# Token mixing, then paged sliding-window attention with QK norm and rotary

A Trainium2 kernel in raw Bass, and a series of changes to it. Each change is traced through the code, then its result is given.

Five engine streams run in one Block and are ordered only by semaphores, with most buffers cut from one ARENA tensor whose columns are reused from phase to phase. The first phase mixes tokens with per-sequence weights (`layer0`), projects keys and values, rotates the keys on the vector engine, normalises them, and stores the new rows to HBM. The vector engine also works out which new token wins each cache slot (`win_idx`); old blocks and new rows are merged in the order 2, 0, 1 by `merge_k` on the scalar engine and `merge_v` on the vector engine, while the queries are projected and rotated in eight chunks. The last phase walks 32 query tiles as a software pipeline: the pool gathers cached and updated blocks, the vector engine turns and masks, the scalar engine takes exponentials, and the tensor engine scores, attends and projects.

## The inputs

The reference program's inputs, by name, type and shape:

~~~text
x: float32 [128, 32, 256]
itok_B_1_198: int32 [128]
itok_Bx257_0_4111: int32 [128, 257]
itok_B_37_3939: int32 [128]
L0_cond_weights: float32 [200, 32, 32]
L1_cond_Wq: float32 [256, 256]
L1_cond_Wk: float32 [128, 256]
L1_cond_Wv: float32 [128, 256]
L1_cond_Wo: float32 [256, 256]
L1_cond_q_norm_scale: float32 [32]
L1_cond_k_norm_scale: float32 [32]
L1_cond_k_blocks: float32 [4112, 4, 16, 32]
L1_cond_v_blocks: float32 [4112, 4, 16, 32]
~~~

## The kernel

This version passes the check below. Parts that the changes do not touch are left out, as marked.

~~~python
import numpy as np
import concourse.bass as bass
from concourse import mybir
from contextlib import ExitStack
F32 = mybir.dt.float32
I32 = mybir.dt.int32
ALU = mybir.AluOpType
ACT = mybir.ActivationFunctionType
AX = mybir.AxisListType
P = 128
B, T, D = 128, 32, 256
H, G, HD = 8, 4, 32
H2 = H // G
HALF = HD // 2
BLOCK, WINDOW = 16, 128
NBLK = 257
CACHE = 16 * NBLK
CONDS = 200
EPS = 1e-6
THETA = 10000.0
SCALE = 256.0 ** (-0.5)
BW = G * BLOCK * HD
TOK = G * HD
TPS = P // T
NT = B // TPS
NG = NT // 2
SLOTS = 11
PADDED = 16
BACK = WINDOW // BLOCK
WR = 3
KEYS = SLOTS * BLOCK
CH = KEYS // 2
NW = WR * B
SPREAD = (0, 2, 1)
ORDER = (2, 0, 1)
SKIP = 65536.0
BIG = float(2.0 ** 100)
HUGE = 3.0e38
TWO_PI_A, TWO_PI_B = 6.28125, 0.0019350051879882812
TWO_PI_C = float(2 * np.pi - TWO_PI_A - TWO_PI_B)
ROUND = float(1.5 * 2 ** 23)
PI_IN = 3.1415925
def constants():
# ... lines 44 to 46 left out
    row = lambda a: np.tile(np.asarray(a, np.float64).reshape(1, -1), (P, 1))
# ... lines 48 to 72 left out
def build(nc, at, x, cond, table, kv_lens, l0_w, wq, wk, wv, wo, q_scale, k_scale, k_blocks, v_blocks, consts, out):
    with ExitStack() as ctx:
        def sb(name, cols, dt=F32):
            return ctx.enter_context(nc.sbuf_tensor(name, [P, cols], dt))
        def sem(name):
            return ctx.enter_context(nc.semaphore(name))
        l0_rows = nc.dram_tensor("l0_rows", (B, T * HD), F32, kind="Internal").ap()
        new_kv = nc.dram_tensor("new_kv", (B * T, 2 * TOK), F32, kind="Internal").ap()
        upd = [nc.dram_tensor(n, (NW, BW), F32, kind="Internal").ap() for n in ("updated_k", "updated_v")]
        X = sb("x_res", NT * D)
        Q = sb("q_rows", NT * D)
        CST = sb("consts", consts.shape[1])
        WO_T = sb("wo_t", H2 * D)
        WQ_T = sb("wq_t", 2 * D)[:, :]
        RSTD_Q = sb("rstd_q", NT * H)
        ROWS = sb("rows", 512)[:, :]
        small = sb("small", 520)
        ints = sb("ints", 120, I32)
        ARENA = sb("arena", 31744)
        def c(name, a=0, b=None):
            s, n = at[name]
            return CST[:, s + a:s + (n if b is None else b)]
# ... lines 95 to 118 left out
        def region(s, n):
            return ARENA[:, s:s + n]
        BASE = [[region(4096 * j + 2048 * kv, BW) for kv in range(2)] for j in range(WR)]
        W_RAW = region(8192, 1536).rearrange("p (o d) -> p o d", d=D)
        TBL_I = ARENA[:, 9728:9728 + NBLK].bitcast(I32)
        TBL = region(9728 + NBLK, NBLK)
        ANG = [region(10242 + 512 * i, NT * HALF) for i in range(3)]
        R0 = 12288
        MERGE = [region(R0 + 4096 * j, BLOCK * 2 * TOK) for j in range(WR)]
        ROW = region(R0, NT * 2 * TOK).rearrange("p (j c) -> p j c", c=2 * TOK)
        A1 = R0 + 8192
        L0_W = region(A1, NT * HD).rearrange("p (j d) -> p j d", d=HD)
        W_DIAG = [region(A1 + 1024 + P * i, P) for i in range(8)]
        W_DIAG4 = [region(A1 + 1024 + 512 * i, 512).rearrange("p (j s d) -> p j s d", j=4, s=TPS) for i in range(2)]
        W_KV = region(A1 + 2048, 2 * D).rearrange("p (c n) -> p c n", c=2)
        X1S = [region(A1 + 2560 + D * i, D) for i in range(2)]
        X1T = [region(A1 + 3072 + D * i, D) for i in range(2)]
        SQ, TA, TB = (region(24576 + 1024 * i, 1024) for i in range(3))
        DIAG = SQ[:, 0:512]
        JUNK = [region(25600 + 2 * B * i, 2 * B) for i in range(8)]
        TABS = [region(27648 + 1024 * i, NT * HD).rearrange("p (j d) -> p j d", d=HD) for i in range(4)]
        COS_Q, SIN_Q, COS_K, SIN_K = TABS
        SS_K, SD_K = RSTD_Q[:, 0:NT * G], RSTD_Q[:, NT * G:2 * NT * G]
        def spare(at_, n):
            return Q[:, T * HD + at_:T * HD + at_ + n]
        MATCHES = spare(0, SLOTS * NW)
        CAND = spare(0, BLOCK * 2 * B).rearrange("p (o j b) -> p o j b", j=2, b=B)
        COVERS = spare(4224, BLOCK * B).rearrange("p (o b) -> p o b", b=B)
        EQ = spare(4224, WR * NW)
        SAME = [region(25600 + NW * i, NW) for i in range(2)]
        SAME_W = [region(25600 + NW * (2 + i), NW) for i in range(2)]
        LHS = [region(25600 + 4 * NW + P * i, P) for i in range(2)]
        CODE = spare(4224 + 2048, WR * B)
        XQS = sb("xq_now", D)[:, :]
        XQT = [sb(f"xq_turned{i}", D)[:, :] for i in range(2)]
        KG = [region(8192, BW), region(20480, BW)]
        VG = [region(10240, BW), region(22528, BW)]
        KT = [region(12288, BW), region(4096, BW)]
        VT = [region(14336, BW), region(6144, BW)]
        PR = [region(H * KEYS * i, H * KEYS).rearrange("p (h k) -> p h k", k=KEYS) for i in range(2)]
        PT = [region(16384 + 2048 * i, 2048) for i in range(2)]
        QD = [region(24576 + 1024 * i, 1024).rearrange("p (h n) -> p h n", n=P) for i in range(2)]
        VR = [region(26624 + 1024 * i, 1024) for i in range(2)]
        AT = [region(28672 + D * i, D) for i in range(2)]
        R32 = [region(29184 + D * i, D) for i in range(2)]
        Y = [region(29696 + D * i, D) for i in range(2)]
        QS = [region(30208 + D * i, D) for i in range(2)]
        RB = region(30720, D)
        MASK = [region(30976 + KEYS * i, KEYS) for i in range(2)]
        LOWER = region(31328, KEYS)
        NMAX = [region(31504 + H * i, H) for i in range(2)]
        SUMS = [region(31520 + H * i, H) for i in range(2)]
        PS = [ctx.enter_context(nc.psum_tensor(f"bank{i}", [P, 512], F32)) for i in range(8)]
        S_BANK = ((0, 1, 2, 0), (1, 2, 0, 1))
        S_AGO = ((2, 2, 5, 3), (3, 3, 3, 3))
        O_PS, R_PS, Y_PS = PS[6][:, 0:D], PS[7][:, 0:D], PS[7][:, D:2 * D]
# ... lines 175 to 206 left out
        KC, KN = 4, NT // 4
        QC, QN = 8, NT // 8
# ... lines 209 to 214 left out
        def lay(copy, merge, base, kv, done, *more):
            copy(merge.rearrange("p (o c) -> p o c", o=BLOCK)[:, :, TOK * kv:TOK * (kv + 1)]
                 .rearrange("p o (g d) -> p g o d", g=G),
                 base[kv].rearrange("p (g o d) -> p g o d", g=G, o=BLOCK), *more).then_inc(done, 1)
        def lay_back(copy, base, merge, kv, done, *more):
            copy(base[kv].rearrange("p (g o d) -> p g o d", g=G, o=BLOCK),
                 merge.rearrange("p (o c) -> p o c", o=BLOCK)[:, :, TOK * kv:TOK * (kv + 1)]
                 .rearrange("p o (g d) -> p g o d", g=G), *more).then_inc(done, 1)
        def scale_keys(engine, n, done):
            k4 = ROW[:, KN * n:KN * (n + 1), 0:TOK].rearrange("p j (g d) -> p j g d", d=HD)
            engine.tensor_tensor(k4, k4, SD_K[:, HD * n:HD * (n + 1)].rearrange("p (j g) -> p j g", g=G)
                                 .unsqueeze(3).to_broadcast([P, KN, G, HD]), ALU.mult).then_inc(done, 1)
        block = ctx.enter_context(nc.Block())
        @block.sync
        def _(sp):
            sp.dma_start(kv_i, kv_lens.rearrange("(b o) -> b o", o=1)).then_inc(ints_in, 16)
            sp.dma_start(TBL_I, table).then_inc(ints_in, 16)
            sp.dma_start(CST[:, :], consts).then_inc(consts_in, 16)
            sp.dma_start(W_RAW[:, 0:2, :], wq.rearrange("(o p) d -> p o d", p=P)).then_inc(w_in, 16)
            sp.dma_start(W_RAW[:, 2, :], wk).then_inc(w_in, 16)
            sp.dma_start(W_RAW[:, 3, :], wv).then_inc(w_in, 16)
            sp.wait_ge(l0_got, 16)
            sp.dma_start(l0_rows, Q[:, 0:T * HD]).then_inc(l0_kept, 16)
            sp.dma_start(qk_gain[:, 0:HD], q_scale.rearrange("(o d) -> o d", o=1).to_broadcast([P, HD])).then_inc(gain_in, 16)
            sp.dma_start(qk_gain[:, 2 * HD:3 * HD], k_scale.rearrange("(o d) -> o d", o=1).to_broadcast([P, HD])).then_inc(gain_in, 16)
            for o in range(2):
                for e in range(H2):
                    sp.dma_start(W_RAW[:, 4 + o, P * e:P * (e + 1)].rearrange("p (g d) -> p g d", d=HD),
                                 wo[P * o:P * (o + 1), :].rearrange("p (g e d) -> p e g d", e=H2, d=HD)[:, e]).then_inc(w_in, 16)
            x_tiles = x.rearrange("(j s) c t -> (s c) j t", s=TPS)
            for n in range(4):
                if n == 1:
                    sp.wait_ge(l0_kept, 16)
                    sp.dma_start(L0_W, l0_rows.rearrange("(j s) (c d) -> (s c) j d", s=TPS, d=HD)).then_inc(l0_in, 16)
                sp.dma_start(x3[:, 8 * n:8 * n + 8, :], x_tiles[:, 8 * n:8 * n + 8, :]).then_inc(x_in if n else x_first_in, 16)
            new_rows = new_kv.rearrange("(j p) c -> p j c", p=P)
            def store_new(n, a, b):
                sp.dma_start(new_rows[:, KN * n:KN * (n + 1), a:b], ROW[:, KN * n:KN * (n + 1), a:b]).then_inc(kv_stored, 16)
            for n in range(KC):
                sp.wait_ge(kv_kept, KN * (n + 1))
                store_new(n, TOK, 2 * TOK)
            for n in range(KC):
                if n < 2:
                    sp.wait_ge(k_scaled_pool, n + 1)
                else:
                    sp.wait_ge(k_scaled, n - 1)
                store_new(n, 0, TOK)
            for i, j in enumerate(ORDER):
                sp.wait_ge(merged_k, i + 1)
                sp.dma_start(upd[0][P * j:P * (j + 1), :], BASE[j][0]).then_inc(upd_k_stored[j], 16)
                sp.wait_ge(merged_v, i + 1)
                sp.dma_start(upd[1][P * j:P * (j + 1), :], BASE[j][1]).then_inc(upd_v_stored[j], 16)
            out_tiles = out.rearrange("(j s) c t -> j (s c) t", s=TPS)
            with sp.Fori(0, NG) as g:
                for b2 in range(2):
                    sp.wait_ge(y_set, 2 * g + b2 + 1)
                    sp.dma_start(out_tiles[bass.ds(2 * g + b2, 1)].rearrange("o p t -> p (o t)"),
                                 Y[b2]).then_inc(y_sent[b2], 16)
            for b2 in range(2):
                sp.wait_ge(y_sent[b2], 16 * NG)
        @block.gpsimd
        def _(pool):
            steps = [0]
            def link(ins):
                steps[0] += 1
                ins.then_inc(pool_step, 1)
                pool.wait_ge(pool_step, steps[0])
# ... lines 282 to 299 left out
            def table_q(n):
                pool.tensor_tensor(*table_parts(COS_Q, SIN_Q, 0)[n], ALU.mult).then_inc(tables_q, 1)
# ... lines 302 to 335 left out
            for n in range(2):
                scale_keys(pool, n, k_scaled_pool)
            def gather_cache(g, buf, got, cache):
                pool.indirect_dma_start(buf[g % 2], None, cache.rearrange("n g o d -> n (g o d)"),
                                        bass.IndirectOffsetOnAxis(idx_cache[:, g:g + 1], 0),
                                        bounds_check=CACHE - 1, oob_is_err=False).then_inc(got[g % 2], 16)
            keys, values = (KG, k_in, k_blocks, upd[0]), (VG, v_in, v_blocks, upd[1])
            pool.wait_ge(win_set, 1)
            pool.wait_ge(kv_stored, 16 * 2 * KC)
            for i, j in enumerate(ORDER):
                if i:
# ... lines 347 to 354 left out
                if i == 1:
                    pool.wait_ge(idx_set, 2)
                    pool.wait_ge(upd_k_stored[ORDER[0]], 16)
                    pool.wait_ge(upd_v_stored[ORDER[0]], 16)
                    for g in range(2):
                        gather_cache(g, *keys[:3])
                        gather_cache(g, *values[:3])
            def gather_new(g, buf, got, new):
                pool.wait_ge(got[g % 2], 32 * (g // 2) + 16)
                pool.indirect_dma_start(buf[g % 2], None, new,
                                        bass.IndirectOffsetOnAxis(idx_upd[:, g:g + 1], 0),
                                        bounds_check=NW - 1, oob_is_err=False).then_inc(got[g % 2], 16)
            def gather(g, buf, got, cache, new):
                gather_cache(g, buf, got, cache)
                gather_new(g, buf, got, new)
            def scale_q(n):
                pool.tensor_tensor(QS[n % 2].rearrange("p (h d) -> p h d", d=HD),
                                   q3[:, n, :].rearrange("p (h d) -> p h d", d=HD),
                                   RSTD_Q[:, H * n:H * (n + 1)].unsqueeze(2).to_broadcast([P, H, HD]),
                                   ALU.mult).then_inc(q_scaled, 1)
            pool.wait_ge(q_rstd, QC)
            scale_q(0)
            scale_q(1)
            for g in range(2):
                for what, stored in ((keys, upd_k_stored), (values, upd_v_stored)):
                    if g == 0:
                        for j in range(WR):
                            pool.wait_ge(stored[j], 16)
                    gather_new(g, what[0], what[1], what[3])
            for n in range(NT):
                if n >= 2:
                    pool.wait_ge(qd_set, n - 1)
                    scale_q(n)
                if n // 2 + 2 < NG:
                    if n % 2 == 0:
                        pool.wait_ge(kt_set, n + 2)
                        gather(n // 2 + 2, *keys)
                    else:
                        pool.wait_ge(vt_set, n + 1)
                        gather(n // 2 + 2, *values)
        @block.vector
        def _(dve):
            steps = [0]
            def link(ins):
                steps[0] += 1
                ins.then_inc(dve_step, 1)
                dve.wait_ge(dve_step, steps[0])
            dve.wait_ge(ints_in, 32)
            link(dve.tensor_scalar(a_i, kv_i, 4, None, ALU.arith_shift_right))
            dve.tensor_copy(kv_f, kv_i).then_inc(dve_step, 1)
            dve.tensor_copy(TBL, TBL_I).then_inc(dve_step, 1)
            steps[0] += 2
            link(dve.tensor_copy(a_f, a_i))
            dve.wait_ge(consts_in, 16)
            dve.tensor_scalar(by_tile[:, 0:NT], c("in_tile"), kv_f, None, ALU.mult).then_inc(spread_rhs, 1)
            dve.tensor_scalar(by_tile[:, NT:2 * NT], c("in_tile"), a_f, None, ALU.mult).then_inc(spread_rhs, 1)
            link(dve.scalar_tensor_tensor(r_f, a_f, -float(BLOCK), kv_f, ALU.mult, ALU.add))
            link(dve.tensor_scalar(slot_no, c("slot"), a_f, -float(BACK), ALU.add, ALU.add))
            link(dve.tensor_scalar(slot_no, slot_no, 0.0, float(NBLK - 1), ALU.max, ALU.min))
            link(dve.memset(blk, SKIP))
            for s in range(SLOTS):
                dve.scalar_tensor_tensor(MATCHES[:, NBLK * s:NBLK * (s + 1)], c("column"), slot_no[:, s:s + 1], TBL,
                                         ALU.is_equal, ALU.mult, accum_out=blk[:, s:s + 1]).then_inc(dve_step, 1)
            steps[0] += SLOTS
            dve.wait_ge(dve_step, steps[0])
            for j in range(WR):
                dve.tensor_scalar(DIAG[:, B * j:B * (j + 1)], c("ident"), blk[:, BACK + SPREAD[j]:BACK + SPREAD[j] + 1], None,
                                  ALU.mult).then_inc(diag_set, 1)
            dve.tensor_scalar(DIAG[:, NW:NW + B], c("ident"), r_f, None, ALU.mult).then_inc(diag_set, 1)
            dve.tensor_copy(base_idx, blk[:, BACK:BACK + WR]).then_inc(base_set, 1)
            dve.wait_ge(spread_ps, 1)
            link(dve.tensor_scalar(pos, PS[6][:, 0:NT], c("t"), None, ALU.add))
            link(dve.scalar_tensor_tensor(hi, PS[6][:, NT:2 * NT], -float(BLOCK), pos, ALU.mult, ALU.add))
# ... lines 428 to 455 left out
            dve.tensor_tensor(COVERS, c("off").unsqueeze(2).to_broadcast(per_off),
                              r_row.unsqueeze(1).to_broadcast(per_off), ALU.is_ge).then_inc(dve_step, 1)
            steps[0] += 1
            link(dve.tensor_tensor(codes[0], c("first_code"), r_row, ALU.subtract))
            for j in (1, 2):
                dve.tensor_scalar(codes[j], codes[0], float(BLOCK * j), None, ALU.add).then_inc(dve_step, 1)
            steps[0] += 2
            dve.wait_ge(dve_step, steps[0])
            dve.tensor_tensor(CAND[:, :, 0, :], COVERS, codes[0].unsqueeze(1).to_broadcast(per_off), ALU.mult).then_inc(dve_step, 1)
            steps[0] += 1
            link(dve.scalar_tensor_tensor(CAND[:, :, 1, :], COVERS, 0.0, codes[2].unsqueeze(1).to_broadcast(per_off),
                                          ALU.is_equal, ALU.mult))
            for j in range(WR):
                dve.tensor_scalar(EQ[:, NW * j:NW * (j + 1)], ROWS[:, 0:NW], blk[:, BACK + j:BACK + j + 1], None,
                                  ALU.is_equal).then_inc(dve_step, 1)
            steps[0] += WR
            dve.wait_ge(dve_step, steps[0])
            first = steps[0]
            def last_writer(n, same, codes_, to):
                if n >= len(JUNK):
                    dve.wait_ge(dve_step, first + n - len(JUNK) + 1)
                dve.tensor_tensor_reduce(out=JUNK[n % len(JUNK)][:, 0:codes_.shape[-1]], in0=same, in1=codes_, scale=1.0,
                                         scalar=0.0, op0=ALU.mult, op1=ALU.max, accum_out=to).then_inc(dve_step, 1)
            for j in range(WR):
                for o in range(BLOCK):
# ... lines 481 to 483 left out
                last_writer(WR * BLOCK + j, EQ[:, NW * j + 2 * B:NW * (j + 1)], codes[1], won_whole[:, j:j + 1])
            steps[0] = first + WR * (BLOCK + 1)
            dve.wait_ge(dve_step, steps[0])
            won3 = won.rearrange("p (j o) -> p j o", o=BLOCK)
            link(dve.tensor_tensor(won3, won3, won_whole.unsqueeze(2).to_broadcast([P, WR, BLOCK]), ALU.max))
            nobody = JUNK[0][:, 0:WR * BLOCK]
            link(dve.tensor_scalar(nobody, won, 0.0, SKIP, ALU.is_equal, ALU.mult))
            link(dve.tensor_tensor(won3, won3, c("off").unsqueeze(1).to_broadcast([P, WR, BLOCK]), ALU.add))
            dve.scalar_tensor_tensor(win_idx, won, -float(BLOCK + 1), nobody, ALU.add, ALU.add).then_inc(win_set, 1)
            dve.wait_ge(win_set, 1)
            for n in range(KC):
                tiles = slice(KN * n, KN * (n + 1))
                k4 = ROW[:, tiles, 0:TOK].rearrange("p j (g d) -> p j g d", d=HD)
                ta, tb = (a.rearrange("p (j g d) -> p j g d", g=G, d=HD) for a in (TA, TB))
                dve.wait_ge(kv_kept, KN * (n + 1))
                dve.tensor_tensor(ta, k4, COS_K[:, tiles, :].unsqueeze(2).to_broadcast([P, KN, G, HD]),
                                  ALU.mult).then_inc(dve_step, 1)
                for half in range(2):
                    dve.tensor_tensor(tb[:, :, :, HALF * half:HALF * (half + 1)],
                                      k4[:, :, :, HALF * (1 - half):HALF * (2 - half)],
                                      SIN_K[:, tiles, HALF * half:HALF * (half + 1)].unsqueeze(2)
                                      .to_broadcast([P, KN, G, HALF]), ALU.mult).then_inc(dve_step, 1)
                steps[0] += 3
                dve.wait_ge(k_squared, n + 1)
                dve.tensor_reduce(SS_K[:, HD * n:HD * (n + 1)], SQ.rearrange("p (h d) -> p h d", d=HD), AX.X,
                                  ALU.add).then_inc(k_summed, 1)
                if n == KC - 1:
                    dve.wait_ge(k_root, 1)
                    dve.reciprocal(SD_K[:, 0:HD * n], SD_K[:, 0:HD * n]).then_inc(k_inverted, 1)
                dve.wait_ge(dve_step, steps[0])
                link(dve.tensor_tensor(k4, ta, tb, ALU.add))
            dve.wait_ge(k_inverted, 1)
            scale_keys(dve, 2, k_scaled)
            dve.wait_ge(k_root, 2)
            dve.reciprocal(SD_K[:, HD * 3:], SD_K[:, HD * 3:]).then_inc(k_inverted, 1)
            dve.wait_ge(k_inverted, 2)
            scale_keys(dve, 3, k_scaled)
            for s in range(SLOTS):
                same = SAME[s % len(SAME)]
                link(dve.tensor_scalar(same, ROWS[:, 0:NW], blk[:, s:s + 1], None, ALU.is_equal))
                dve.tensor_tensor_reduce(out=SAME_W[s % len(SAME)], in0=same, in1=c("writer"), scale=1.0, scalar=0.0,
                                         op0=ALU.mult, op1=ALU.max, accum_out=match[:, s:s + 1]).then_inc(dve_step, 1)
                steps[0] += 1
            dve.wait_ge(dve_step, steps[0])
            link(dve.tensor_scalar(miss, match, 0.0, SKIP, ALU.is_gt, ALU.mult))
            link(dve.tensor_tensor(blk[:, 0:SLOTS], blk[:, 0:SLOTS], miss, ALU.add))
            lhs = [a.rearrange("p (s k) -> p s k", k=PADDED) for a in LHS]
            place = c("seq_of_slot").unsqueeze(2).to_broadcast([P, 8, PADDED])
            link(dve.tensor_tensor(lhs[0], blk.unsqueeze(1).to_broadcast([P, 8, PADDED]), place, ALU.mult))
            link(dve.tensor_scalar(miss, match, 0.0, SKIP, ALU.is_equal, ALU.mult))
            link(dve.scalar_tensor_tensor(blk[:, 0:SLOTS], match, -1.0, miss, ALU.add, ALU.add))
            dve.tensor_tensor(lhs[1], blk.unsqueeze(1).to_broadcast([P, 8, PADDED]), place, ALU.mult).then_inc(lhs_set, 1)
            dve.wait_ge(idx_ps, 1)
            dve.tensor_copy(idx_cache, PS[6][:, 0:NG]).then_inc(idx_set, 1)
            dve.tensor_copy(idx_upd, PS[6][:, NG:2 * NG]).then_inc(idx_set, 1)
            unit = dve.alloc_register("units_scored")
            dve.reg_mov(unit, 0)
            def spread_q(n, b2):
                dve.wait_ge(q_scaled, n + 1)
                for rg in range(TPS):
                    ins = dve.transpose(QD[b2][T * rg:T * (rg + 1), :, T * rg:T * (rg + 1)],
                                        QS[b2][T * rg:T * (rg + 1), :].rearrange("p (h d) -> p h d", d=HD))
                ins.then_inc(qd_set, 1)
            def mask_lower(n):
                dve.tensor_scalar(LOWER, c("neg_dist"), lo[:, bass.ds(n, 1)], 0.0, ALU.add, ALU.max).then_inc(mask_set, 1)
            def mask(n, b2):
                dve.wait_ge(mask_set, 2 * n + 1)
                dve.scalar_tensor_tensor(MASK[b2], c("dist"), hi[:, bass.ds(n, 1)], LOWER, ALU.subtract, ALU.max).then_inc(mask_set, 1)
            base = steps[0]
            def rotate_q(n):
                tiles = bass.ds(QN * n, QN)
                qt = q3[:, tiles, :].rearrange("p j (h d) -> p j h d", d=HD)
                ta, tb = (a.rearrange("p (j h d) -> p j h d", j=QN, h=H) for a in (TA, TB))
                wide = [P, QN, H, HD]
                dve.wait_ge(q_squared, n + 1)
                dve.tensor_reduce(ss, SQ.rearrange("p (h d) -> p h d", d=HD), AX.X, ALU.add).then_inc(q_summed, 1)
                dve.tensor_tensor(ta, qt, COS_Q[:, tiles, :].unsqueeze(2).to_broadcast(wide), ALU.mult).then_inc(dve_step, 1)
                for half in range(2):
                    dve.tensor_tensor(tb[:, :, :, HALF * half:HALF * (half + 1)],
                                      qt[:, :, :, HALF * (1 - half):HALF * (2 - half)],
                                      SIN_Q[:, tiles, HALF * half:HALF * (half + 1)].unsqueeze(2).to_broadcast([P, QN, H, HALF]),
                                      ALU.mult).then_inc(dve_step, 1)
                dve.wait_ge(dve_step, base + 4 * n + 3)
                dve.tensor_tensor(qt, ta, tb, ALU.add).then_inc(dve_step, 1)
                dve.wait_ge(q_root, n + 1)
                dve.reciprocal(RSTD_Q[:, bass.ds(QN * H * n, QN * H)], sd).then_inc(q_rstd, 1)
                dve.wait_ge(dve_step, base + 4 * n + 4)
            dve.wait_ge(tables_q, 4)
            dve.wait_ge(kv_stored, 16 * 2 * KC)
            for j in ORDER[1:]:
                dve.wait_ge(base_in[j], 32)
                lay(dve.tensor_copy, MERGE[j], BASE[j], 1, laid_v)
            def merge_v(j):
                dve.wait_ge(won_in[j], 16 * BLOCK)
                lay_back(dve.tensor_copy, BASE[j], MERGE[j], 1, merged_v)
            for (a, b), j in zip(((0, 3), (3, 6), (6, QC)), ORDER):
                with dve.Fori(a, b) as n:
                    rotate_q(n)
                if b == QC:
                    steps[0] = base + 4 * QC
                    for b2 in range(2):
                        link(dve.memset(QD[b2], 0.0))
                    mask_lower(0)
                    mask(0, 0)
                    spread_q(0, 0)
                merge_v(j)
            def turn(buf, turned, got, done, g, p, half):
                dve.wait_ge(got[p], 16 * (g - p) + 32)
                cols = slice(BW // 2 * half, BW // 2 * (half + 1))
                dve.transpose(turned[p][:, cols].rearrange("p (g k o) -> p g o k", g=G // 2, o=BLOCK),
                              buf[p][:, cols].rearrange("p (g o d) -> p g o d", g=G // 2, d=HD)).then_inc(done, 1)
            def lower(n, b2, g):
                dve.wait_ge(mask_set, 2 * n + 2)
# ... lines 597 to 599 left out
                for h2 in range(H2):
                    h = H2 * g + h2
                    dve.tensor_tensor_reduce(out=PR[b2][:, h, :], in0=PS[S_BANK[b2][g]][:, KEYS * h2:KEYS * (h2 + 1)],
                                             in1=MASK[b2], scale=1.0, scalar=HUGE, op0=ALU.add, op1=ALU.min,
                                             accum_out=NMAX[b2][:, h:h + 1]).then_inc(masked, 1)
            def invert(n, b2):
                dve.wait_ge(probs, 8 * n + 8)
                dve.reciprocal(SUMS[b2], SUMS[b2]).then_inc(inverted, 1)
# ... lines 608 to 621 left out
            def stage(n, m, i):
                b2, p, loop = m % 2, m // 2 % 2, not isinstance(n, int)
                new, prev, old = loop or n < NT, loop or 1 <= n <= NT, loop or 2 <= n < NT + 2
                g = 2 * i + p
                more = loop or (g + 1 < NG if new else False)
                if new:
                    lower(n, b2, 0)
                if loop or n >= 3:
                    sent = 16 * (g - 2 if b2 == 0 else g - 1)
                    add_res(n - 3, 1 - b2, sent if loop or n >= 5 else None)
                if loop or n + 1 < NT:
                    mask_lower(n + 1)
                    spread_q(n + 1, 1 - b2)
                if new:
                    lower(n, b2, 1)
                if prev:
                    invert(n - 1, 1 - b2)
                if loop or n + 1 < NT:
                    mask(n + 1, 1 - b2)
                if prev:
                    repeat_r(n - 1, 1 - b2)
                turn_args = ((KG, KT, k_in, kt_set), (VG, VT, v_in, vt_set))[b2]
                if more:
                    turn(*turn_args, g + 1, 1 - p, 0)
                if new:
                    lower(n, b2, 2)
                if old:
                    scale_o(n - 2, b2)
                if new:
                    lower(n, b2, 3)
                if more:
                    turn(*turn_args, g + 1, 1 - p, 1)
# ... lines 654 to 658 left out
                    for half in range(2):
                        turn(VG, VT, v_in, vt_set, 0, 0, half)
            with dve.Fori(1, NT // 4 - 1) as i:
                for m in range(4):
                    stage(4 * i + m, m, i)
            for n in range(NT - 4, NT + 3):
                stage(n, n % 4, n // 4)
        @block.scalar
        def _(act):
            for half in range(2):
                act.wait_ge(turned, half + 1)
                act.activation(WQ_T[:, D * half:D * (half + 1)], PS[half][:, 0:D], ACT.Copy).then_inc(kept_w, 1)
                act.activation(W_KV[:, half, :], PS[half][:, D:2 * D], ACT.Copy).then_inc(kept_w, 1)
            act.wait_ge(turned, 3)
            act.activation(WO_T[:, :], PS[2][:, :], ACT.Copy).then_inc(kept_w, 1)
            act.wait_ge(rows_ps, 1)
            act.activation(ROWS, PS[7][:, :], ACT.Copy).then_inc(rows_set, 1)
            act.wait_ge(angles, 1)
            act.activation(ANG[1], ANG[0], ACT.Sin).then_inc(sines, 1)
            act.activation(ANG[2], ANG[0], ACT.Sin, scale=0.5).then_inc(sines, 1)
            def stage_x1(j, slot):
                act.wait_ge(l0_done, j + 1)
                act.activation(X1S[slot], PS[slot][:, 0:D], ACT.Copy).then_inc(x1s_set, 1)
            def keep_x1(j, slot):
                act.activation(X[:, bass.ds(D * j, D)], PS[slot][:, 0:D], ACT.Copy).then_inc(x1_kept, 1)
            def turned_x1(j, slot):
                act.wait_ge(x1_turned, j + 1)
                act.activation(X1T[slot], PS[2 + slot][:, 0:D], ACT.Copy).then_inc(x1t_set, 1)
            def keep_kv(j, slot):
                act.wait_ge(kv_done, j + 1)
                act.activation(ROW[:, bass.ds(j, 1), :].rearrange("p o c -> p (o c)"), PS[4 + slot][:, 0:D],
                               ACT.Copy).then_inc(kv_kept, 1)
            def tiles8(k):
                for u in range(8):
                    j, slot = 8 * k + u, u % 2
                    static = isinstance(k, int)
                    turned_x1(j, slot)
                    if not static or j + 1 < NT:
                        stage_x1(j + 1, 1 - slot)
                        keep_x1(j + 1, 1 - slot)
                    if not static or j:
                        keep_kv(j - 1, 1 - slot)
# ... lines 701 to 706 left out
            keep_kv(NT - 1, 1)
            act.wait_ge(k_summed, KC - 1)
            act.wait_ge(kv_kept, NT)
            act.activation(SQ.rearrange("p (j c) -> p j c", c=TOK), ROW[:, KN * (KC - 1):NT, 0:TOK],
                           ACT.Square).then_inc(k_squared, 1)
            act.activation(SD_K[:, 0:HD * (KC - 1)], SS_K[:, 0:HD * (KC - 1)], ACT.Sqrt, bias=c("eps"),
                           scale=1.0 / HD).then_inc(k_root, 1)
            act.wait_ge(k_summed, KC)
            act.activation(SD_K[:, HD * (KC - 1):], SS_K[:, HD * (KC - 1):], ACT.Sqrt, bias=c("eps"),
# ... lines 716 to 722 left out
            def turned_xq(j, slot):
                act.wait_ge(xq_turned, j + 1)
                act.activation(XQT[slot], PS[2 + slot][:, 0:D], ACT.Copy).then_inc(xqt_set, 1)
            def keep_q(j, slot):
                act.wait_ge(q_done, j + 1)
                act.activation(Q[:, bass.ds(D * j, D)], PS[4 + slot][:, 0:D], ACT.Copy).then_inc(q_kept, 1)
            def root_q(n):
                act.wait_ge(q_summed, n + 1)
                act.activation(sd, ss, ACT.Sqrt, bias=c("eps"), scale=1.0 / HD).then_inc(q_root, 1)
            def chunk_q(n):
                static = isinstance(n, int)
                for u in range(QN):
                    j, slot = QN * n + u, u % 2
                    turned_xq(j, slot)
                    if not static or j + 1 < NT:
                        stage_xq(j + 1)
                    if not static or j:
                        keep_q(j - 1, 1 - slot)
                    if u == 0 and (not static or n):
                        square_q(n - 1)
            def square_q(n):
                if not isinstance(n, int) or n:
                    root_q(n - 1)
                act.wait_ge(q_kept, QN * n + QN)
                act.activation(SQ, Q[:, bass.ds(QN * D * n, QN * D)], ACT.Square).then_inc(q_squared, 1)
            def merge_k(j):
                act.wait_ge(won_in[j], 16 * BLOCK)
                lay_back(act.activation, BASE[j], MERGE[j], 0, merged_k, ACT.Copy)
            act.wait_ge(x1_kept, NT)
            act.wait_ge(win_set, 1)
            stage_xq(0)
            chunk_q(0)
            act.wait_ge(kv_stored, 16 * 2 * KC)
            for j in ORDER[1:]:
                act.wait_ge(base_in[j], 32)
                lay(act.activation, MERGE[j], BASE[j], 0, laid_k, ACT.Copy)
            chunk_q(1)
            with act.Fori(2, 4) as n:
                chunk_q(n)
            merge_k(ORDER[0])
            with act.Fori(4, QC - 1) as n:
                chunk_q(n)
            merge_k(ORDER[1])
            chunk_q(QC - 1)
            keep_q(NT - 1, 1)
            square_q(QC - 1)
            root_q(QC - 1)
            merge_k(ORDER[2])
            def exps(n, b2, g):
                for h2 in range(H2):
                    h = H2 * g + h2
                    act.wait_ge(masked, 8 * n + h + 1)
                    act.activation(PR[b2][:, h, :], PR[b2][:, h, :], ACT.Exp, bias=NMAX[b2][:, h:h + 1], scale=-1.0,
                                   accum_out=SUMS[b2][:, h:h + 1]).then_inc(probs, 1)
            def keep_p(n, b2, g):
                act.wait_ge(p_turned, 4 * n + g + 1)
                act.activation(PT[b2][0:CH, 512 * g:512 * (g + 1)], PS[3 + g % 2][0:CH, :], ACT.Copy).then_inc(p_kept, 1)
            def keep_v(n, b2, ch):
                act.wait_ge(v_turned, 2 * n + ch + 1)
                act.activation(VR[b2][0:CH, 512 * ch:512 * (ch + 1)], PS[5][0:CH, :], ACT.Copy).then_inc(v_kept, 1)
            def keep_r(n):
                act.wait_ge(r_spread, n + 1)
                act.activation(RB, R_PS, ACT.Copy).then_inc(r_kept, 1)
            def stage(n, m):
                b2, loop = m % 2, not isinstance(n, int)
                new, prev, old = loop or n < NT, loop or 1 <= n <= NT, loop or 2 <= n < NT + 2
                for g in range(G):
                    if new and g < 3:
                        exps(n, b2, g)
                    if old and g == 1:
                        keep_r(n - 2)
                    if prev and g in (1, 2):
                        keep_v(n - 1, 1 - b2, g - 1)
                    if prev:
                        keep_p(n - 1, 1 - b2, g)
                if new:
                    exps(n, b2, 3)
            for n in range(4):
                stage(n, n)
            with act.Fori(1, NT // 4) as i:
                for m in range(4):
                    stage(4 * i + m, m)
            for n in range(NT, NT + 2):
                stage(n, n % 4)
        @block.tensor
        def _(pe):
            ident = c("ident")
            pe.wait_ge(consts_in, 16)
            pe.wait_ge(w_in, 16 * 7)
            for half in range(2):
                for o in range(4):
                    ins = pe.transpose(PS[half][:, P * o:P * (o + 1)], W_RAW[:, o, P * half:P * (half + 1)], ident)
                ins.then_inc(turned, 1)
            for e in range(H2):
                for o in range(2):
                    ins = pe.transpose(PS[2][:, D * e + P * o:D * e + P * (o + 1)],
                                       W_RAW[:, 4 + o, P * e:P * (e + 1)], ident)
            ins.then_inc(turned, 1)
            pe.wait_ge(spread_rhs, 2)
            pe.matmul(PS[6][:, 0:2 * NT], c("token_of_seq"), by_tile, start=True, stop=True).then_inc(spread_ps, 1)
            pe.wait_ge(diag_set, 4)
            pe.matmul(PS[7][:, :], c("ones"), DIAG, start=True, stop=True).then_inc(rows_ps, 1)
            def layer0(k, u):
                if isinstance(k, int) and 8 * k + u == 8:
                    pe.wait_ge(x_in, 48)
                if u % 4 == 0:
                    pe.wait_ge(w_diag_set, 2 * k + u // 4 + 1)
                pe.matmul(PS[u % 2][:, 0:D], W_DIAG[u % 8], X[:, bass.ds(D * (8 * k + u), D)], start=True, stop=True).then_inc(l0_done, 1)
            def project_kv(slot):
                for half in range(2):
                    ins = pe.matmul(PS[4 + slot][:, 0:D], X1T[slot][:, P * half:P * (half + 1)], W_KV[:, half, :],
                                    start=(half == 0), stop=(half == 1))
                ins.then_inc(kv_done, 1)
# ... lines 836 to 846 left out
            pe.wait_ge(kept_w, 5)
            pe.wait_ge(x_first_in, 16)
            layer0(0, 0)
            tiles8(0)
            with pe.Fori(1, NT // 8 - 1) as k:
                tiles8(k)
            tiles8(NT // 8 - 1)
            pe.wait_ge(x1t_set, NT)
            project_kv(1)
            pe.wait_ge(lhs_set, 1)
            for i in range(2):
                ins = pe.matmul(PS[6][:, NG * i:NG * (i + 1)], LHS[i], c("in_group"), start=True, stop=True)
            ins.then_inc(idx_ps, 1)
            def turn_xq(j, slot):
                pe.wait_ge(xq_set, j + 1)
                for half in range(2):
                    ins = pe.transpose(PS[2 + slot][:, P * half:P * (half + 1)], XQS[:, P * half:P * (half + 1)], ident)
                ins.then_inc(xq_turned, 1)
            def project_q(slot):
                for half in range(2):
                    ins = pe.matmul(PS[4 + slot][:, 0:D], XQT[slot][:, P * half:P * (half + 1)],
                                    WQ_T[:, D * half:D * (half + 1)], start=(half == 0), stop=(half == 1))
                ins.then_inc(q_done, 1)
            turn_xq(0, 0)
            turn_xq(1, 1)
            project_q(0)
            with pe.Fori(1, NT // 2) as i:
                for u in range(2):
                    turn_xq(2 * i + u, u)
                    project_q(1 - u)
            pe.wait_ge(xqt_set, NT)
            project_q(1)
            def keys_of(buf, g, b2):
                return buf[:, 512 * g + 256 * b2:512 * g + 256 * b2 + KEYS]
            def score(n, b2, p, g):
                ago = S_AGO[b2][g]
                if not isinstance(n, int) or 4 * n + g >= ago:
                    pe.wait_ge(masked, 8 * n + 2 * (g - ago + 1))
                for h2 in range(H2):
# ... lines 886 to 934 left out
            def stage(n, m):
                b2, p, p_prev = m % 2, m // 2 % 2, (m - 1) // 2 % 2
                loop = not isinstance(n, int)
                new, prev, old = loop or n < NT, loop or 1 <= n <= NT, loop or 2 <= n < NT + 2
                if new:
                    if b2 == 0:
                        pe.wait_ge(kt_set, n + 2)
                    pe.wait_ge(qd_set, n + 1)
                    score(n, b2, p, 0)
                for g in range(G):
                    if old and g == 1:
                        attend(n - 2, b2)
                        spread_r(n - 2, b2)
                    if prev and g in (1, 2):
                        if b2 == 1 and g == 1:
                            pe.wait_ge(vt_set, n + 1)
                        turn_v(n - 1, 1 - b2, p_prev, g - 1)
                    if prev:
                        turn_p(n - 1, 1 - b2, g)
                    if new and g + 1 < G:
                        score(n, b2, p, g + 1)
                if old:
                    project_o(n - 2, b2)
# ... lines 958 to 964 left out
def kernel(x, itok_B_1_198, itok_Bx257_0_4111, itok_B_37_3939, L0_cond_weights, L1_cond_Wq, L1_cond_Wk, L1_cond_Wv,
# ... lines 966 to 977 left out
    aps = {n: nc.dram_tensor(f"in_{n}", a.shape, mybir.dt.from_np(a.dtype), kind="ExternalInput").ap()
           for n, a in ((k[3:], v) for k, v in arrays.items())}
    out = nc.dram_tensor("out", (B, T, D), F32, kind="ExternalOutput").ap()
# ... lines 981 to 983 left out
~~~

## The check

Each version is built for the chip and then run in the instruction-level simulator with its race detector on. The run must end, and the outputs must be finite and agree with the reference within bounds. A version can fail by a data race (a PSUM bank conflict among them), a semaphore race, a deadlock, NaN or inf, wrong values, a read of memory that it has not written, or a refusal by the build. The simulator fills memory that was never written with NaN and refuses most reads of bytes that still belong to an earlier tile.

## Change 1, to the kernel above

~~~diff
--- before.py
+++ after.py
@@ -490,7 +490,6 @@
             link(dve.tensor_scalar(nobody, won, 0.0, SKIP, ALU.is_equal, ALU.mult))
             link(dve.tensor_tensor(won3, won3, c("off").unsqueeze(1).to_broadcast([P, WR, BLOCK]), ALU.add))
             dve.scalar_tensor_tensor(win_idx, won, -float(BLOCK + 1), nobody, ALU.add, ALU.add).then_inc(win_set, 1)
-            dve.wait_ge(win_set, 1)
             for n in range(KC):
                 tiles = slice(KN * n, KN * (n + 1))
                 k4 = ROW[:, tiles, 0:TOK].rearrange("p j (g d) -> p j g d", d=HD)
~~~

The change drops the vector engine's own wait on win_set between the write of win_idx and the loop that rotates the new keys. Two things are to be checked: whether the first write of TA stays behind the last read of nobody, which lies in JUNK[0] on the same columns, and whether every reader of win_idx is ordered behind its write by a wait of its own.

`nobody` is `JUNK[0][:, 0:WR * BLOCK]`, 48 columns from arena column 25600, and `TA` is 1024 columns from that same column. The write of `win_idx` reads `nobody` and signals `.then_inc(win_set, 1)`. It does not raise dve_step, so the last `link`, which waited for the add into `won3`, does not cover it.

The next vector instruction is now the product into `ta` for n = 0. The one wait in front of it is `dve.wait_ge(kv_kept, KN * (n + 1))`, a count of 8 from `keep_kv`. On the scalar stream those calls stand above `act.wait_ge(win_set, 1)`, so they carry nothing about `win_idx`. The vector queue starts the two in order, but the start of one is not the completion of the other. The write of `TA` is unordered against the read of `nobody`, which is a data race.

For the readers, win_set is raised by the write of `win_idx` itself, and `pool.wait_ge(win_set, 1)` stands in front of the pool's ORDER loop. That place holds.

Verdict: it fails with a data race.

Result: the version failed with a data race.

~~~text
RaceCondition: Single-core race (core 0)
WRITE(arena) without proper synchronization with prior op READ(arena) which is DVE instruction #164, but this WRITE is only synchronized with DVE instructions through #163.
Prior Instruction I-867 : DVE TensorScalarPtr wait:S[dve_step]>=98 out=[dt.int32@ints_set+6:[[120, 128], [1, 48]]] in=[dt.float32@small_set+404:[[520, 128], [1, 48]], -17, dt.float32@arena_set+25600:[[31744, 128], [1, 48]]] op0=AluOpType.add reverse0=False op1=AluOpType.add reverse1=False apply_transpose=False is_tensor_scalar_addr=False is_scalar_tensor_tensor=True is_tensor_tensor_scan=False negate_second_output=False  update:S[win_set]++1
[cut]
~~~

## Change 2, to the kernel above

~~~diff
--- before.py
+++ after.py
@@ -576,7 +576,7 @@
             def merge_v(j):
                 dve.wait_ge(won_in[j], 16 * BLOCK)
                 lay_back(dve.tensor_copy, BASE[j], MERGE[j], 1, merged_v)
-            for (a, b), j in zip(((0, 3), (3, 6), (6, QC)), ORDER):
+            for (a, b), j in zip(((0, 2), (2, 5), (5, QC)), ORDER):
                 with dve.Fori(a, b) as n:
                     rotate_q(n)
                 if b == QC:
~~~

The change moves merge_v for the first two entries of ORDER one rotate_q chunk earlier, so the chunks are split 2, 3, 3. Two things are to be checked: whether won_in[j] can reach its count at each new merge_v without work that the vector engine does only later, and whether the three loops still run every rotate_q once with the dve_step counts that its waits expect.

ORDER is (2, 0, 1), and `rotate_q` raises q_summed, q_rstd and dve_step. The trip that now follows `merge_v(2)` is n = 2. Its q_summed count of 3 is awaited by `root_q(2)`, inside `chunk_q(4)`; on the scalar stream that stands behind `merge_k(ORDER[0])`, which waits for the same `won_in[2]` at 256. Its q_rstd count serves `pool.wait_ge(q_rstd, QC)`, which needs all 8 and stands below the pool's ORDER loop. For `merge_v(0)` the trip is n = 5: q_summed 6 is awaited by `root_q(5)` in `chunk_q(7)`, behind `merge_k(ORDER[1])` and its wait on `won_in[0]`. Neither trip feeds the count in question, and `merge_v(1)` still follows all eight.

The ranges give 2 + 3 + 3 = 8 trips. Each raises dve_step by 4 (one `ta`, two `tb`, one `qt`), against waits for `base + 4 * n + 3` and `base + 4 * n + 4`. `lay_back` raises merged_v alone, so these counts match, and `steps[0] = base + 4 * QC` is still set when b is QC.

Verdict: it passes the check.

Result: the version passed the check.

## Change 3, to the kernel above

~~~diff
--- before.py
+++ after.py
@@ -491,7 +491,18 @@
             link(dve.tensor_tensor(won3, won3, c("off").unsqueeze(1).to_broadcast([P, WR, BLOCK]), ALU.add))
             dve.scalar_tensor_tensor(win_idx, won, -float(BLOCK + 1), nobody, ALU.add, ALU.add).then_inc(win_set, 1)
             dve.wait_ge(win_set, 1)
+            def match_slots(a, b):
+                for s in range(a, b):
+                    same = SAME[s % 2]
+                    link(dve.tensor_scalar(same, ROWS[:, 0:NW], blk[:, s:s + 1], None, ALU.is_equal))
+                    dve.tensor_tensor_reduce(out=SAME_W[s % 2], in0=same, in1=c("writer"), scale=1.0, scalar=0.0,
+                                             op0=ALU.mult, op1=ALU.max, accum_out=match[:, s:s + 1]).then_inc(dve_step, 1)
+                    steps[0] += 1
+            EARLY = 7
             for n in range(KC):
+                if n == KC - 1:
+                    match_slots(0, EARLY)
+                    dve.wait_ge(dve_step, steps[0])
                 tiles = slice(KN * n, KN * (n + 1))
                 k4 = ROW[:, tiles, 0:TOK].rearrange("p j (g d) -> p j g d", d=HD)
                 ta, tb = (a.rearrange("p (j g d) -> p j g d", g=G, d=HD) for a in (TA, TB))
@@ -518,12 +529,7 @@
             dve.reciprocal(SD_K[:, HD * 3:], SD_K[:, HD * 3:]).then_inc(k_inverted, 1)
             dve.wait_ge(k_inverted, 2)
             scale_keys(dve, 3, k_scaled)
-            for s in range(SLOTS):
-                same = SAME[s % len(SAME)]
-                link(dve.tensor_scalar(same, ROWS[:, 0:NW], blk[:, s:s + 1], None, ALU.is_equal))
-                dve.tensor_tensor_reduce(out=SAME_W[s % len(SAME)], in0=same, in1=c("writer"), scale=1.0, scalar=0.0,
-                                         op0=ALU.mult, op1=ALU.max, accum_out=match[:, s:s + 1]).then_inc(dve_step, 1)
-                steps[0] += 1
+            match_slots(EARLY, SLOTS)
             dve.wait_ge(dve_step, steps[0])
             link(dve.tensor_scalar(miss, match, 0.0, SKIP, ALU.is_gt, ALU.mult))
             link(dve.tensor_tensor(blk[:, 0:SLOTS], blk[:, 0:SLOTS], miss, ALU.add))
~~~

The change computes the first seven columns of match before the last chunk of the key rotation and leaves the other four where they were. Two things are to be checked: whether SAME and SAME_W, which share columns with TA and TB, are ordered against the rotation's accesses on both sides, and whether blk and the early columns of match keep their values until miss is computed.

`TA` is arena columns 25600 to 26623 and `TB` 26624 to 27647; two SAME and two SAME_W buffers of 384 columns fill 25600 to 27135. Chunk n = 2 ends with `link(dve.tensor_tensor(k4, ta, tb, ALU.add))`, which waits for the last read of both. `match_slots(0, EARLY)` then raises dve_step 14 times, two per slot. Each buffer returns two slots later, and the `link` of the slot between has waited for the earlier reduce. `dve.wait_ge(dve_step, steps[0])` waits for all 14 before chunk n = 3 writes `ta`. That chunk ends in its own `link`, so slots 7 to 10 write SAME behind its reads. Both sides are ordered.

Between the early call and `miss`, chunk n = 3, the second reciprocal and the two `scale_keys` calls write `ta`, `tb`, SS_K, SD_K and the keys in ROW. `blk` is next written by the add of `miss`, below both calls. Each reduce writes its own column of `match`, 0 to 6 early and 7 to 10 late, and the wait on dve_step in front of `miss` covers all eleven.

Verdict: it passes the check.

Result: the version passed the check.

## Change 4, to the kernel above

~~~diff
--- before.py
+++ after.py
@@ -853,10 +853,6 @@
             tiles8(NT // 8 - 1)
             pe.wait_ge(x1t_set, NT)
             project_kv(1)
-            pe.wait_ge(lhs_set, 1)
-            for i in range(2):
-                ins = pe.matmul(PS[6][:, NG * i:NG * (i + 1)], LHS[i], c("in_group"), start=True, stop=True)
-            ins.then_inc(idx_ps, 1)
             def turn_xq(j, slot):
                 pe.wait_ge(xq_set, j + 1)
                 for half in range(2):
@@ -870,10 +866,16 @@
             turn_xq(0, 0)
             turn_xq(1, 1)
             project_q(0)
-            with pe.Fori(1, NT // 2) as i:
-                for u in range(2):
-                    turn_xq(2 * i + u, u)
-                    project_q(1 - u)
+            for a, b in ((1, 4), (4, NT // 2)):
+                with pe.Fori(a, b) as i:
+                    for u in range(2):
+                        turn_xq(2 * i + u, u)
+                        project_q(1 - u)
+                if a == 1:
+                    pe.wait_ge(lhs_set, 1)
+                    for i in range(2):
+                        ins = pe.matmul(PS[6][:, NG * i:NG * (i + 1)], LHS[i], c("in_group"), start=True, stop=True)
+                    ins.then_inc(idx_ps, 1)
             pe.wait_ge(xqt_set, NT)
             project_q(1)
             def keys_of(buf, g, b2):
~~~

The change moves the wait on lhs_set and the two LHS matmuls into PS[6] from before the query projection to after its first eight tiles are turned. Two things are to be checked: whether project_q writes PS[4] and PS[5] only after keep_kv has read them, and whether lhs_set can be reached while the tensor engine and, through it, chunk_q are held at that point.

`project_q` writes PS[4] and PS[5], last read by `keep_kv(30, 0)` and `keep_kv(31, 1)`. On the scalar stream `act.wait_ge(kv_kept, NT)` waits for all 32 of those reads, and `stage_xq(0)` stands below it. `turn_xq(0, 0)` and `turn_xq(1, 1)` wait for xq_set 1 and 2 in front of `project_q(0)`, counts that start with `stage_xq(0)`. The banks are read before any projection writes them, without help from lhs_set.

At the new wait the tensor engine has turned tiles 0 to 7 and made seven projections; the stagings for these are `stage_xq(0)` and those in `chunk_q(0)` and `chunk_q(1)`. `chunk_q(1)` stands behind kv_stored 128 and base_in, and its `square_q(0)` calls no `root_q`, so no count of `rotate_q` is needed. The keys that kv_stored awaits are scaled by the pool and, above lhs_set, by the vector engine. base_in cannot lie behind idx_set on the pool, since there the next wait is for upd_k_stored[2], which needs `merge_k(ORDER[0])`, below the base_in waits on the scalar stream. The scalar engine goes no further than `turned_xq(8, 0)` in `chunk_q(2)`. From win_set to lhs_set the vector engine waits on the scalar engine for kv_kept 32, k_squared 4 and k_root 2, all signalled above `stage_xq(0)`, and win_set is itself awaited there. So lhs_set arrives. LHS lies inside `TB`, and `dve.wait_ge(idx_ps, 1)` keeps `rotate_q` off it until the matmuls have read it.

Verdict: it passes the check.

Result: the version passed the check.

## Change 5, on top of change 4

This one passes the check and is taken as given; a later change starts from it.

~~~diff
--- before.py
+++ after.py
@@ -364,9 +364,6 @@
                 pool.indirect_dma_start(buf[g % 2], None, new,
                                         bass.IndirectOffsetOnAxis(idx_upd[:, g:g + 1], 0),
                                         bounds_check=NW - 1, oob_is_err=False).then_inc(got[g % 2], 16)
-            def gather(g, buf, got, cache, new):
-                gather_cache(g, buf, got, cache)
-                gather_new(g, buf, got, new)
             def scale_q(n):
                 pool.tensor_tensor(QS[n % 2].rearrange("p (h d) -> p h d", d=HD),
                                    q3[:, n, :].rearrange("p (h d) -> p h d", d=HD),
@@ -381,17 +378,21 @@
                         for j in range(WR):
                             pool.wait_ge(stored[j], 16)
                     gather_new(g, what[0], what[1], what[3])
-            for n in range(NT):
-                if n >= 2:
-                    pool.wait_ge(qd_set, n - 1)
-                    scale_q(n)
-                if n // 2 + 2 < NG:
+            for n in range(NT - 1):
+                if n + 2 < NT:
+                    pool.wait_ge(qd_set, n + 1)
+                    scale_q(n + 2)
+                g, last = n // 2 + 2, (n - 1) // 2 + 2
+                if n and last < NG:
+                    what = (keys, values)[(n - 1) % 2]
+                    gather_new(last, what[0], what[1], what[3])
+                if g < NG:
                     if n % 2 == 0:
                         pool.wait_ge(kt_set, n + 2)
-                        gather(n // 2 + 2, *keys)
+                        gather_cache(g, *keys[:3])
                     else:
                         pool.wait_ge(vt_set, n + 1)
-                        gather(n // 2 + 2, *values)
+                        gather_cache(g, *values[:3])
         @block.vector
         def _(dve):
             steps = [0]
@@ -491,7 +492,18 @@
             link(dve.tensor_tensor(won3, won3, c("off").unsqueeze(1).to_broadcast([P, WR, BLOCK]), ALU.add))
             dve.scalar_tensor_tensor(win_idx, won, -float(BLOCK + 1), nobody, ALU.add, ALU.add).then_inc(win_set, 1)
             dve.wait_ge(win_set, 1)
+            def match_slots(a, b):
+                for s in range(a, b):
+                    same = SAME[s % 2]
+                    link(dve.tensor_scalar(same, ROWS[:, 0:NW], blk[:, s:s + 1], None, ALU.is_equal))
+                    dve.tensor_tensor_reduce(out=SAME_W[s % 2], in0=same, in1=c("writer"), scale=1.0, scalar=0.0,
+                                             op0=ALU.mult, op1=ALU.max, accum_out=match[:, s:s + 1]).then_inc(dve_step, 1)
+                    steps[0] += 1
+            EARLY = 7
             for n in range(KC):
+                if n == KC - 1:
+                    match_slots(0, EARLY)
+                    dve.wait_ge(dve_step, steps[0])
                 tiles = slice(KN * n, KN * (n + 1))
                 k4 = ROW[:, tiles, 0:TOK].rearrange("p j (g d) -> p j g d", d=HD)
                 ta, tb = (a.rearrange("p (j g d) -> p j g d", g=G, d=HD) for a in (TA, TB))
@@ -518,12 +530,7 @@
             dve.reciprocal(SD_K[:, HD * 3:], SD_K[:, HD * 3:]).then_inc(k_inverted, 1)
             dve.wait_ge(k_inverted, 2)
             scale_keys(dve, 3, k_scaled)
-            for s in range(SLOTS):
-                same = SAME[s % len(SAME)]
-                link(dve.tensor_scalar(same, ROWS[:, 0:NW], blk[:, s:s + 1], None, ALU.is_equal))
-                dve.tensor_tensor_reduce(out=SAME_W[s % len(SAME)], in0=same, in1=c("writer"), scale=1.0, scalar=0.0,
-                                         op0=ALU.mult, op1=ALU.max, accum_out=match[:, s:s + 1]).then_inc(dve_step, 1)
-                steps[0] += 1
+            match_slots(EARLY, SLOTS)
             dve.wait_ge(dve_step, steps[0])
             link(dve.tensor_scalar(miss, match, 0.0, SKIP, ALU.is_gt, ALU.mult))
             link(dve.tensor_tensor(blk[:, 0:SLOTS], blk[:, 0:SLOTS], miss, ALU.add))
@@ -665,14 +672,14 @@
                 stage(n, n % 4, n // 4)
         @block.scalar
         def _(act):
+            act.wait_ge(rows_ps, 1)
+            act.activation(ROWS, PS[7][:, :], ACT.Copy).then_inc(rows_set, 1)
             for half in range(2):
                 act.wait_ge(turned, half + 1)
                 act.activation(WQ_T[:, D * half:D * (half + 1)], PS[half][:, 0:D], ACT.Copy).then_inc(kept_w, 1)
                 act.activation(W_KV[:, half, :], PS[half][:, D:2 * D], ACT.Copy).then_inc(kept_w, 1)
             act.wait_ge(turned, 3)
             act.activation(WO_T[:, :], PS[2][:, :], ACT.Copy).then_inc(kept_w, 1)
-            act.wait_ge(rows_ps, 1)
-            act.activation(ROWS, PS[7][:, :], ACT.Copy).then_inc(rows_set, 1)
             act.wait_ge(angles, 1)
             act.activation(ANG[1], ANG[0], ACT.Sin).then_inc(sines, 1)
             act.activation(ANG[2], ANG[0], ACT.Sin, scale=0.5).then_inc(sines, 1)
@@ -757,12 +764,15 @@
                 act.wait_ge(base_in[j], 32)
                 lay(act.activation, MERGE[j], BASE[j], 0, laid_k, ACT.Copy)
             chunk_q(1)
-            with act.Fori(2, 4) as n:
+            for (a, b), j in zip(((2, 3), (3, 6)), ORDER):
+                if b - a == 1:
+                    chunk_q(a)
+                else:
+                    with act.Fori(a, b) as n:
+                        chunk_q(n)
+                merge_k(j)
+            with act.Fori(6, QC - 1) as n:
                 chunk_q(n)
-            merge_k(ORDER[0])
-            with act.Fori(4, QC - 1) as n:
-                chunk_q(n)
-            merge_k(ORDER[1])
             chunk_q(QC - 1)
             keep_q(NT - 1, 1)
             square_q(QC - 1)
@@ -808,6 +818,10 @@
         def _(pe):
             ident = c("ident")
             pe.wait_ge(consts_in, 16)
+            pe.wait_ge(spread_rhs, 2)
+            pe.matmul(PS[6][:, 0:2 * NT], c("token_of_seq"), by_tile, start=True, stop=True).then_inc(spread_ps, 1)
+            pe.wait_ge(diag_set, 4)
+            pe.matmul(PS[7][:, :], c("ones"), DIAG, start=True, stop=True).then_inc(rows_ps, 1)
             pe.wait_ge(w_in, 16 * 7)
             for half in range(2):
                 for o in range(4):
@@ -818,10 +832,6 @@
                     ins = pe.transpose(PS[2][:, D * e + P * o:D * e + P * (o + 1)],
                                        W_RAW[:, 4 + o, P * e:P * (e + 1)], ident)
             ins.then_inc(turned, 1)
-            pe.wait_ge(spread_rhs, 2)
-            pe.matmul(PS[6][:, 0:2 * NT], c("token_of_seq"), by_tile, start=True, stop=True).then_inc(spread_ps, 1)
-            pe.wait_ge(diag_set, 4)
-            pe.matmul(PS[7][:, :], c("ones"), DIAG, start=True, stop=True).then_inc(rows_ps, 1)
             def layer0(k, u):
                 if isinstance(k, int) and 8 * k + u == 8:
                     pe.wait_ge(x_in, 48)
~~~

## Change 6, to the kernel above

~~~diff
--- before.py
+++ after.py
@@ -381,17 +381,21 @@
                         for j in range(WR):
                             pool.wait_ge(stored[j], 16)
                     gather_new(g, what[0], what[1], what[3])
-            for n in range(NT):
-                if n >= 2:
-                    pool.wait_ge(qd_set, n - 1)
-                    scale_q(n)
-                if n // 2 + 2 < NG:
+            for n in range(NT - 1):
+                if n + 2 < NT:
+                    pool.wait_ge(qd_set, n + 1)
+                    scale_q(n + 2)
+                g, last = n // 2 + 2, (n - 1) // 2 + 2
+                if n and last < NG:
+                    what = (keys, values)[(n - 1) % 2]
+                    gather_new(last, what[0], what[1], what[3])
+                if g < NG:
                     if n % 2 == 0:
                         pool.wait_ge(kt_set, n + 2)
-                        gather(n // 2 + 2, *keys)
+                        gather_cache(g, *keys[:3])
                     else:
                         pool.wait_ge(vt_set, n + 1)
-                        gather(n // 2 + 2, *values)
+                        gather_cache(g, *values[:3])
         @block.vector
         def _(dve):
             steps = [0]
@@ -665,14 +669,14 @@
                 stage(n, n % 4, n // 4)
         @block.scalar
         def _(act):
+            act.wait_ge(rows_ps, 1)
+            act.activation(ROWS, PS[7][:, :], ACT.Copy).then_inc(rows_set, 1)
             for half in range(2):
                 act.wait_ge(turned, half + 1)
                 act.activation(WQ_T[:, D * half:D * (half + 1)], PS[half][:, 0:D], ACT.Copy).then_inc(kept_w, 1)
                 act.activation(W_KV[:, half, :], PS[half][:, D:2 * D], ACT.Copy).then_inc(kept_w, 1)
             act.wait_ge(turned, 3)
             act.activation(WO_T[:, :], PS[2][:, :], ACT.Copy).then_inc(kept_w, 1)
-            act.wait_ge(rows_ps, 1)
-            act.activation(ROWS, PS[7][:, :], ACT.Copy).then_inc(rows_set, 1)
             act.wait_ge(angles, 1)
             act.activation(ANG[1], ANG[0], ACT.Sin).then_inc(sines, 1)
             act.activation(ANG[2], ANG[0], ACT.Sin, scale=0.5).then_inc(sines, 1)
@@ -757,12 +761,15 @@
                 act.wait_ge(base_in[j], 32)
                 lay(act.activation, MERGE[j], BASE[j], 0, laid_k, ACT.Copy)
             chunk_q(1)
-            with act.Fori(2, 4) as n:
+            for (a, b), j in zip(((2, 3), (3, 6)), ORDER):
+                if b - a == 1:
+                    chunk_q(a)
+                else:
+                    with act.Fori(a, b) as n:
+                        chunk_q(n)
+                merge_k(j)
+            with act.Fori(6, QC - 1) as n:
                 chunk_q(n)
-            merge_k(ORDER[0])
-            with act.Fori(4, QC - 1) as n:
-                chunk_q(n)
-            merge_k(ORDER[1])
             chunk_q(QC - 1)
             keep_q(NT - 1, 1)
             square_q(QC - 1)
@@ -808,6 +815,10 @@
         def _(pe):
             ident = c("ident")
             pe.wait_ge(consts_in, 16)
+            pe.wait_ge(spread_rhs, 2)
+            pe.matmul(PS[6][:, 0:2 * NT], c("token_of_seq"), by_tile, start=True, stop=True).then_inc(spread_ps, 1)
+            pe.wait_ge(diag_set, 4)
+            pe.matmul(PS[7][:, :], c("ones"), DIAG, start=True, stop=True).then_inc(rows_ps, 1)
             pe.wait_ge(w_in, 16 * 7)
             for half in range(2):
                 for o in range(4):
~~~

The change delays each gather_new of the pool's tile loop by one step, adds the by_tile and DIAG matmuls before the w_in wait, moves the ROWS copy to the head of the scalar stream, and shifts two merge_k calls. Two things are to be checked: whether every matmul into PS[6] and PS[7] is ordered against those banks' readers and its operands' writers, and whether both gathers into each buffer precede its turn.

The new lines at the head of the tensor stream wait for spread_rhs 2, write PS[6], raise spread_ps to 1, and write PS[7] behind diag_set 4. The old pair below the W_RAW transposes remains, so PS[6] is written twice. Once spread_ps is 1, the vector engine reads PS[6] for `pos` and PS[6][:, NT:2 * NT] for `hi`. The second matmul's `pe.wait_ge(spread_rhs, 2)` is already met, and the newest vector count the tensor engine holds, diag_set 4, was signalled before those reads. Nothing orders the second write of bank 6 against them. The Trainium skill's PSUM page states that a TensorE write and a VectorE read in one bank and quadrant at once raise an error and can corrupt the read, so equal values do not help.

The second PS[7] matmul has the same fault against the ROWS copy, but stands below on the tensor stream, so bank 6 is met first.

`gather_new` waits for `32 * (g // 2) + 16` and adds 16; `turn` waits for 16 more than that wait. Both gathers precede it, and that place holds.

Verdict: it fails with a data race.

Result: the version failed with a data race.

~~~text
PsumBankConflict: PSUM bank conflict (core 0): PE WRITE(bank6) and the earlier DVE READ(bank6) both use PSUM bank 6, partitions 0-31, and nothing orders them: the earlier instruction is DVE instruction #30 and engine PE is only synchronized with DVE instructions through #25. Two engines may not access one 2048-byte PSUM bank within the same 32-partition quadrant at the same time, reads included and whether or not their bytes overlap (here partitions 0-127 on DVE and 0-127 on PE): the bank is one single-ported RAM per partition and the hardware does not arbitrate. On trn2 the NEFF runs to completion and NRT reports TRAINIUM_NC_ERROR_TYPE_PSUM_COLLISION (NRT_EXEC_COMPLETED_WITH_ERR, code 1004), a colliding read can return corrupted data and a colliding Activation or DVE write is mostly dropped; measured for every pairing of a PE write, an Activation read or write and a DVE read or write in one block, clean across quadrants and across banks. Order the two with a semaphore wait, or put them on different banks. (neuron-cc's scheduler fences such pairs, in a pass concourse does not run; Tile serializes the accesses to each PSUM bank.)
[cut]
~~~

## Change 7, on top of change 5

~~~diff
--- before.py
+++ after.py
@@ -583,7 +583,7 @@
             def merge_v(j):
                 dve.wait_ge(won_in[j], 16 * BLOCK)
                 lay_back(dve.tensor_copy, BASE[j], MERGE[j], 1, merged_v)
-            for (a, b), j in zip(((0, 3), (3, 6), (6, QC)), ORDER):
+            for (a, b), j in zip(((0, 2), (2, 5), (5, QC)), ORDER):
                 with dve.Fori(a, b) as n:
                     rotate_q(n)
                 if b == QC:
@@ -680,6 +680,8 @@
                 act.activation(W_KV[:, half, :], PS[half][:, D:2 * D], ACT.Copy).then_inc(kept_w, 1)
             act.wait_ge(turned, 3)
             act.activation(WO_T[:, :], PS[2][:, :], ACT.Copy).then_inc(kept_w, 1)
+            act.wait_ge(rows_ps, 1)
+            act.activation(ROWS, PS[7][:, :], ACT.Copy).then_inc(rows_set, 1)
             act.wait_ge(angles, 1)
             act.activation(ANG[1], ANG[0], ACT.Sin).then_inc(sines, 1)
             act.activation(ANG[2], ANG[0], ACT.Sin, scale=0.5).then_inc(sines, 1)
@@ -764,15 +766,12 @@
                 act.wait_ge(base_in[j], 32)
                 lay(act.activation, MERGE[j], BASE[j], 0, laid_k, ACT.Copy)
             chunk_q(1)
-            for (a, b), j in zip(((2, 3), (3, 6)), ORDER):
-                if b - a == 1:
-                    chunk_q(a)
-                else:
-                    with act.Fori(a, b) as n:
-                        chunk_q(n)
-                merge_k(j)
-            with act.Fori(6, QC - 1) as n:
+            with act.Fori(2, 4) as n:
                 chunk_q(n)
+            merge_k(ORDER[0])
+            with act.Fori(4, QC - 1) as n:
+                chunk_q(n)
+            merge_k(ORDER[1])
             chunk_q(QC - 1)
             keep_q(NT - 1, 1)
             square_q(QC - 1)
~~~

The change moves two merge_v calls one rotate_q chunk earlier, puts the merge_k calls after chunks 3 and 6, and adds a copy of PS[7] into ROWS after the WO_T copy. Two things are to be checked: whether won_in[j] can be reached at each new place of merge_v and merge_k, and whether every write of ROWS is ordered against the vector engine's reads of it.

In the version it starts from, `merge_k(ORDER[0])` waits for `won_in[2]` behind `chunk_q(2)`, with q_squared at 2, so the vector engine can be no further than `rotate_q(2)`'s wait for 3. The new `merge_v(2)` stands behind `rotate_q(1)`, the same point. `merge_k(ORDER[1])` stood behind `chunk_q(5)`, with q_squared at 5, and `merge_v(0)` now stands behind `rotate_q(4)`. The later `merge_k` calls follow `chunk_q(3)` and `chunk_q(6)`, which need q_summed 2 and 5, raised in those two rotations. This place holds.

The scalar stream opens with the copy of PS[7] into ROWS, raising rows_set. The added copy writes the same 512 columns. Between them the scalar engine waits for turned 1 to 3 and rows_ps 1, from a tensor engine that has waited for consts_in, spread_rhs, diag_set and w_in. None carries the first copy's completion, so the second write of ROWS races the first. It needs no wait for the vector reads of ROWS: they stand behind `dve.wait_ge(sines, 2)`, and both counts of sines are signalled below the added copy on the scalar stream. Both copy one product, so a chip would hold equal bytes; the check's rule is broken.

Verdict: it fails with a data race.

Result: the version failed with a data race.

~~~text
RaceCondition: Single-core race (core 0)
WRITE(rows) without proper synchronization with prior op WRITE(rows) which is Activation instruction #1, but this WRITE is only synchronized with Activation instructions through #0.
Prior Instruction I-1881 : ACT Activation wait:S[rows_ps]>=1 out=[dt.float32@rows_set:[[512, 128], [1, 512]]] in=[dt.float32@bank7_set:[[512, 128], [1, 512]], 0, 1, 0] func=ActivationFunctionType.Copy  update:S[rows_set]++1
Current Instruction I-1891 : ACT Activation wait:S[rows_ps]>=1 out=[dt.float32@rows_set:[[512, 128], [1, 512]]] in=[dt.float32@bank7_set:[[512, 128], [1, 512]], 0, 1, 0] func=ActivationFunctionType.Copy  update:S[rows_set]++1
~~~
